# A change to a kernel

A Trainium2 kernel in raw Bass. Each change is traced through the code before it is run; then its result is given, and at the end why.

## The inputs

From the reference program:

~~~python
kernel_name = 'mk_vit_tower_d1_tok_img768_r4_d4f4e7'
~~~

The reference program's inputs, by name, type and shape:

~~~text
x: float32 [128, 3, 224, 224]
L0_tok_W_map: float32 [192, 768]
L0_tok_b_map: float32 [192]
L0_tok_class_token: float32 [1, 192]
L0_tok_ln_w: float32 [197, 192]
L0_tok_ln_b: float32 [197, 192]
L0_tok_Wq: float32 [12, 16, 16]
L0_tok_bq: float32 [12, 16]
L0_tok_Wk: float32 [12, 16, 16]
L0_tok_bk: float32 [12, 16]
L0_tok_Wv: float32 [12, 16, 16]
L0_tok_bv: float32 [12, 16]
L0_attn_w_attn: float32 [192, 576]
L0_attn_b_attn: float32 [576]
L0_attn_w_proj: float32 [192, 192]
L0_attn_b_proj: float32 [192]
L0_ffn_W1: float32 [128, 192]
L0_ffn_b1: float32 [128]
L0_ffn_W2: float32 [192, 128]
L0_ffn_b2: float32 [192]
L0_ffn_Wo: float32 [192, 192]
L0_ffn_bo: float32 [192]
L0_ffn_gamma: float32 [192]
L0_ffn_beta: float32 [192]
~~~

## The kernel

This version passes the check below. Parts that the changes do not touch are left out, as marked.

~~~python
from contextlib import ExitStack
import concourse.bass as bass
from concourse import mybir
F32 = mybir.dt.float32
BF16 = mybir.dt.bfloat16
ALU = mybir.AluOpType
ACT = mybir.ActivationFunctionType
AX = mybir.AxisListType
P = 128
IMGS = 2
S = 197
D = 192
HEADS = 12
DH = D // HEADS
DB = D - P
PIX = 768
CH = PIX // P
INNER = 128
LN_EPS = 1e-5
ROWS = [P, S - P]
COLS = [slice(0, P), slice(P, S)]
NT = 2 * IMGS
W = IMGS * S
PARTS = 3
SLOT_Q = [0, 0, 0, 1, 1, 2]
SLOT_K = [0, 1, 2, 0, 1, 0]
KS = len(SLOT_Q) * DH
KM = P - PARTS
QUADS = IMGS * HEADS // 4
STEPS = 4 * QUADS
HG = 8
_SIZES = [("wm", CH * D), ("pos", 2 * D), ("tokb", 2 * D), ("lnw", 2 * D), ("lnb", 2 * D),
# ... lines 33 to 35 left out
CONST = {}
_at = 0
for _name, _n in _SIZES:
    CONST[_name] = (_at, _n)
    _at += _n
NCONST = _at
JOBS = ([("ot1_0", "c1"), ("ot1_1", "c1"), ("mt2", "c2"), ("ot1_2", "c1"), ("ot1_3", "c1")]
        + [("emb_0", "e"), ("xt2_0", "c1"), ("xt2_1", "c1"), ("emb_1", "e")]
        + [(f"g2_{g}", "c1") for g in range(3)] + [("mean", "e"), ("var", "e"), ("", None)]
        + [("ot2_0", "c2"), ("ot2_1", "c2"), ("mt1", "a"), ("ot2_2", "c2"), ("ot2_3", "c2")]
        + [("v1_0", "a"), ("v1_1", "a"), ("xt1_0", "e"), ("xt1_1", "e"), ("at_0", "c2"), ("at_1", "c2")]
        + [("g1_0", "e"), ("g1_1", "e"), ("proj_0", "c2"), ("proj_1", "c2"), ("g1_2", "e")]
        + [("v2_0", "c1"), ("v2_1", "c1"), ("ft_0", "c2"), ("ft_1", "c2")]
        + [("up", "c2"), ("down_0", "c2"), ("down_1", "c2")])
AHEAD = 5
EMBED_MAXIMA = [(0, 3), (1, 0), (1, 3)]
SPILLS = 16 * 4 * PARTS
LOADS = 16 * 2 * 3
NBANK = 3
LENT = NBANK - 1
FIRST = 3
class Body:
    def __init__(self, i, units, before, passes, cores, full=False):
        self.i, self.before, self.passes, self.cores = i, before, passes, cores
        self.c1, self.c2, self.c3, self.a, self.e = (full or 0 <= i + k < units
                                                     for k in (0, -1, -2, 1, 2))
    def has(self, unit):
        return {"c1": self.c1, "c2": self.c2, "a": self.a, "e": self.e, None: False}[unit]
    def jobs_per_bank(self):
        n = [0] * NBANK
        for k, (_, unit) in enumerate(JOBS):
            n[k % NBANK] += self.has(unit)
        return n
    def job(self, name):
        done = list(self.before)
        for k, (other, unit) in enumerate(JOBS):
            done[k % NBANK] = done[k % NBANK] + int(self.has(unit))
            if other == name:
                return k % NBANK, done[k % NBANK]
        raise KeyError(name)
    def last(self, name):
        k = [other for other, _ in JOBS].index(name) % NBANK
        return k, self.before[k]
    def lent(self, s):
        stop = JOBS.index((f"ot{s + 1}_0", ("c1", "c2")[s]))
        return self.before[LENT] + sum(self.has(unit) for _, unit in JOBS[LENT:stop:NBANK])
    def after(self, times=1):
        return ([x + times * n for x, n in zip(self.before, self.jobs_per_bank())],
                self.passes + times * (self.c2 + self.a), self.cores + times * (self.c1 + self.c2))
def pipeline(eng, units, emit):
    before = ([0] * NBANK, 0, 0)
    for i in range(-2, FIRST):
        body = Body(i, units, *before)
        emit(body)
        before = body.after()
    loops = units - 2 - FIRST
    full = Body(FIRST, units, *before, full=True)
    with eng.Fori(FIRST, FIRST + loops) as i:
        t = i - FIRST
        emit(Body(i, units, [x + t * m for x, m in zip(before[0], full.jobs_per_bank())],
                  before[1] + t * 2, before[2] + t * 2, full=True))
    before = full.after(loops)
    for i in range(units - 2, units + 2):
        body = Body(i, units, *before)
        emit(body)
        before = body.after()
def above(value):
    return not isinstance(value, int) or value > 0
def vit_tower(nc: bass.Bass, x, consts, out):
    units = x.shape[0]
    scratch = [[nc.dram_tensor(f"parts_{o}{s}", (PARTS, DH * HEADS, W), BF16).ap() for o in "qk"]
               for s in (1, 2)]
    scratch_max = [nc.dram_tensor(f"parts_max{s}", (PARTS, HEADS, W), BF16).ap() for s in (1, 2)]
    with ExitStack() as ctx:
        def sb(name, shape, dt=F32):
            return ctx.enter_context(nc.sbuf_tensor(name, shape, dt))
        def bank(name):
            return ctx.enter_context(nc.psum_tensor(name, [P, 512], F32))
        def sem(name):
            return ctx.enter_context(nc.semaphore(name))
        def sem2(name):
            return [sem(f"{name}{s}") for s in (1, 2)]
        const = sb("const", [P, NCONST])
        def c(name, *split):
            at, n = CONST[name]
            v = const[:, at:at + n]
            return v.rearrange("p (a n) -> p a n", a=split[0]) if split else v
# ... lines 123 to 127 left out
        down_w = sb("down_w", [P, D])
        down_b = sb("down_b", [P, D])
        xin = sb("xin", [P, IMGS, CH, S])
        tok_next = sb("tok_next", [P, NT, D])
# ... lines 132 to 134 left out
        mv_img = sb("mv_img", [P, 2, IMGS, 2])
# ... lines 136 to 148 left out
        stack_q = [sb(f"stack_q{s}", [P, HEADS, W], BF16) for s in (1, 2)]
        stack_k = [sb(f"stack_k{s}", [P, HEADS, W], BF16) for s in (1, 2)]
# ... lines 151 to 155 left out
        probs = sb("probs", [P, 2, 2, 4, S])
        attT = sb("attT", [P, QUADS, S])
        rden = sb("rden", [P, NT, HEADS])
        att = sb("att", [P, NT, D])
        h1_next = sb("h1_next", [P, NT, D])
        h1 = sb("h1", [P, NT, D])
        mv = sb("mv", [P, NT, 2])
# ... lines 163 to 170 left out
        h2 = sb("h2", [P, NT, D])
        h2b = sb("h2b", [P, NT, D])
        hid = sb("hid", [P, IMGS, S])
        down = sb("down", [P, NT, D])
        y = sb("y", [P, NT, D])
        yn = sb("yn", [P, NT, D])
# ... lines 177 to 180 left out
        work = [bank(f"work{k}") for k in range(NBANK)]
# ... lines 182 to 184 left out
        parts_out = sem2("parts_out")
        stack_in = sem2("stack_in")
        mparts_out = sem2("mparts_out")
        mrows_in = sem2("mrows_in")
        stored = sem("stored")
        zeroed = sem("zeroed")
        set_up = sem("set_up")
        fold_full = sem("fold_full")
        fold_read = sem("fold_read")
        full = [sem(f"work_full{k}") for k in range(NBANK)]
        read = [sem(f"work_read{k}") for k in range(NBANK)]
        mx_full, mx_read = sem("mx_full"), sem("mx_read")
        sc_full, exp_done = sem("sc_full"), sem("exp_done")
# ... lines 198 to 213 left out
        y_done = sem("y_done")
        bsty_done, mvy_done = sem("bsty_done"), sem("mvy_done")
        rstdy_done, yn_done, yg_done = sem("rstdy_done"), sem("yn_done"), sem("yg_done")
        res_done = sem("res_done")
        def tiles():
            return [(2 * b + T, b, T, ROWS[T]) for b in range(IMGS) for T in range(2)]
        block = ctx.enter_context(nc.Block())
        @block.sync
        def _(sp):
            sp.dma_start(const[:, :], consts).then_inc(const_in, 16)
            def load_x(u):
                sp.dma_start(xin[:].rearrange("p b c s -> p (b c s)"),
                             x[u].rearrange("p b c s -> p (b c s)") if isinstance(u, int)
                             else x[bass.ds(u, 1)].rearrange("o p b c s -> (o p) (b c s)")
                             ).then_inc(x_in, 16)
            def spill_parts(s, u):
                for g in range(3):
                    sp.wait_ge(split_done[s], 3 * u + g + 1)
                    if g < 2:
                        pieces = [(scratch[s][g], 0, P, 0, HG)]
                    else:
                        pieces = [(scratch[s][0], 0, DB, HG, HEADS), (scratch[s][1], DB, P, HG, HEADS)]
                    for dram, p0, p1, h0, h1_ in pieces:
                        for part in range(PARTS):
                            sp.dma_start(dram[part].rearrange("(e h) w -> e h w", h=HEADS)[:, h0:h1_, :],
                                         parts[s][p0:p1, g, part, :]).then_inc(parts_out[s], 16)
            def load_stack(s, o, stack, slots):
                src = scratch[s][o].rearrange("a (e h) w -> a e (h w)", h=HEADS)
                for j0, j1 in ((0, 3), (3, 5), (5, 6)):
                    assert len(set(slots[j0:j1])) in (1, j1 - j0)
                    if slots[j0] == slots[j1 - 1]:
                        rows = src[slots[j0]:slots[j0] + 1].broadcast_to((j1 - j0, DH, HEADS * W))
                    else:
                        rows = src[slots[j0]:slots[j1 - 1] + 1]
                    sp.dma_start(stack[DH * j0:DH * j1, :, :].rearrange("p h w -> p (h w)"), rows
                                 ).then_inc(stack_in[s], 16)
            def spill_max(s, u):
                sp.wait_ge(msplit_done[s], u + 1)
                sp.dma_start(scratch_max[s].rearrange("a h w -> h a w"), mparts[s][:]
                             ).then_inc(mparts_out[s], 16)
            def load_max(s, u):
                sp.wait_ge(mparts_out[s], 16 * (u + 1))
                sp.dma_start(stack_q[s][KM:P, :, :], scratch_max[s]).then_inc(mrows_in[s], 16)
            def stacks_and_maxima(load, load_unit, core, rows, rows_unit):
                if load is not None:
                    sp.wait_ge(parts_out[load], SPILLS * (load_unit + 1))
                    if core is not None:
                        sp.wait_ge(sc_full, STEPS * (core + 1))
                    load_stack(load, 0, stack_q[load], SLOT_Q)
                    load_stack(load, 1, stack_k[load], SLOT_K)
                if rows is not None:
                    spill_max(rows, rows_unit)
                    load_max(rows, rows_unit)
            def body(B):
                i = B.i
                if B.e:
                    load_x(i + 2)
                if B.c3:
                    u = i - 2
                    sp.wait_ge(res_done, IMGS * (u + 1))
                    for T in range(2):
                        dst = (out[u] if isinstance(u, int)
                               else out[bass.ds(u, 1)].rearrange("o b s d -> (o b) s d"))
                        sp.dma_start(dst[:, COLS[T], :].rearrange("b s d -> s b d"),
                                     res[0:ROWS[T], T::2, :]).then_inc(stored, 16)
                stacks_and_maxima(0 if B.a else None, i + 1, B.cores if B.c1 else None,
                                  1 if B.c2 else None, i - 1)
                if B.c1:
                    spill_parts(1, i)
                stacks_and_maxima(1 if B.c1 else None, i, B.cores + int(B.c1) if B.c2 else None,
                                  0 if B.a else None, i + 1)
                if B.e:
                    spill_parts(0, i + 2)
            pipeline(nc.sync, units, body)
            sp.wait_ge(stored, 32 * units)
        @block.gpsimd
        def _(pool):
            pool.wait_ge(const_in, 16)
            pool.wait_ge(fold_read, 1)
            nc.gpsimd.tensor_tensor(pos_bias[:], c("pos", 2), c("tokb", 2), ALU.add).then_inc(set_up, 1)
            def split(B, s, u, groups):
                for g in groups:
                    k, count = B.job(f"g{s + 1}_{g}")
                    if g == 0 and above(SPILLS * u):
                        pool.wait_ge(parts_out[s], SPILLS * u)
                    pool.wait_ge(read[k], count)
                    nc.gpsimd.tensor_tensor(parts[s][:, g, 1, :], rest[s][:, g, :],
                                            ones[:].broadcast_to((P, W)),
                                            ALU.mult).then_inc(mid_done[s], 1)
                    pool.wait_ge(mid_done[s], 3 * u + g + 1)
                    nc.gpsimd.tensor_tensor(parts[s][:, g, 2, :], rest[s][:, g, :], parts[s][:, g, 1, :],
                                            ALU.subtract).then_inc(split_done[s], 1)
            def image(t, b):
                return t[:, 2 * b:2 * b + 2, :]
            def inverse_deviations(u, aggregated, eps_added, done):
                pool.wait_ge(aggregated, NT * (u + 1))
                nc.gpsimd.tensor_tensor(var_eps[:], mv[:, :, 1], eps[:], ALU.add).then_inc(eps_added, 1)
                pool.wait_ge(eps_added, u + 1)
                nc.gpsimd.tensor_tensor(rstd[:], var_eps[:], minus_half[:], ALU.pow).then_inc(done, 1)
            def body(B):
                i = B.i
                if B.c3:
                    u = i - 2
                    for b in range(IMGS):
                        k, count = B.last(f"down_{b}")
                        pool.wait_ge(read[k], count)
                        nc.gpsimd.tensor_tensor(image(y, b), image(down, b),
                                                down_b[:].unsqueeze(1).broadcast_to((P, 2, D)),
                                                ALU.add).then_inc(y_done, 1)
                    inverse_deviations(u, mvy_done, epsy_added, rstdy_done)
                    for b in range(IMGS):
                        pool.wait_ge(yn_done, NT * u + 2 * b + 2)
                        nc.gpsimd.tensor_tensor(image(yg, b), image(yn, b),
                                                c("gam").unsqueeze(1).broadcast_to((P, 2, D)),
                                                ALU.mult).then_inc(yg_done, 1)
                    if above(32 * u):
                        pool.wait_ge(stored, 32 * u)
                    for b in range(IMGS):
                        pool.wait_ge(yg_done, IMGS * u + b + 1)
                        nc.gpsimd.tensor_tensor(image(res, b), image(yg, b), image(h2b, b),
                                                ALU.add).then_inc(res_done, 1)
                if B.c1:
                    inverse_deviations(i, mv_done[0], eps_added[0], rstd_done[0])
                if B.a:
                    if B.c1:
                        pool.wait_ge(h1_done, IMGS * (i + 1))
                    nc.gpsimd.tensor_tensor(tok[:], tok_next[:], c("bv1").unsqueeze(1).broadcast_to((P, NT, D)),
                                            ALU.add).then_inc(tok_kept, 1)
                if B.c1:
                    split(B, 1, i, (0, 1, 2))
                if B.e:
# ... lines 345 to 355 left out
                    nc.gpsimd.tensor_tensor(rstd_img[:], var_img[:], minus_half[:, 0:IMGS],
                                            ALU.pow).then_inc(rstdimg_done, 1)
                    pool.wait_ge(rstdimg_done, i + 3)
                    for b in range(IMGS):
                        pool.wait_ge(xw_done, IMGS * (i + 2) + b + 1)
                        nc.gpsimd.tensor_tensor(image(xg, b), image(xw, b),
                                                rstd_img[:, b:b + 1].unsqueeze(2).broadcast_to((P, 2, D)),
                                                ALU.mult).then_inc(xg_done, 1)
                    for b in range(IMGS):
                        pool.wait_ge(xg_done, IMGS * (i + 2) + b + 1)
                        nc.gpsimd.tensor_tensor(image(xl, b), image(xg, b), lnb, ALU.add).then_inc(xl_done, 1)
                    split(B, 0, i + 2, (0, 1))
                if B.c2:
# ... lines 369 to 376 left out
                if B.c1:
                    pool.wait_ge(h1_done, IMGS * (i + 1))
                    nc.gpsimd.tensor_tensor(h1[:], h1_next[:], ones[:].unsqueeze(2).broadcast_to((P, NT, D)),
                                            ALU.mult).then_inc(h1_kept, 1)
            pipeline(nc.gpsimd, units, body)
        @block.scalar
        def _(act):
            act.wait_ge(const_in, 16)
            def exponentials(number):
                def evacuate_values(q):
                    act.wait_ge(av_full, QUADS * number + q + 1)
                    nc.scalar.copy(attT[:, q, :], av_bank[q % 2][:, 0:S]).then_inc(av_read, 1)
                for q in range(QUADS):
                    if above(QUADS * number + q - 1):
                        act.wait_ge(av_full, QUADS * number + q - 1)
                    for j in range(4):
                        hp, T = j // 2, j % 2
                        step = 4 * q + j
                        act.wait_ge(sc_full, STEPS * number + step + 1)
                        nc.scalar.activation(
                            probs[0:ROWS[T], q % 2, T, 2 * hp:2 * hp + 2, :],
                            sc_bank[step % 2][0:ROWS[T], 0:2 * S].rearrange("p (h s) -> p h s", h=2),
                            ACT.Exp, scale=float(DH) ** -0.5).then_inc(exp_done, 1)
                        if j == 0 and q >= 2:
                            evacuate_values(q - 2)
                evacuate_values(QUADS - 2)
                evacuate_values(QUADS - 1)
            def high_parts(B, s, u, groups):
                if 0 in groups and above(SPILLS * u):
                    act.wait_ge(parts_out[s], SPILLS * u)
                for g in groups:
                    k, n = B.job(f"g{s + 1}_{g}")
                    act.wait_ge(full[k], n)
                    nc.scalar.activation(parts[s][:, g, 0, :], work[k][:, 0:W], ACT.Identity,
                                         bias=group_b[s][:, g:g + 1]).then_inc(high_done[s], 1)
            def high_max(B, s, u):
                if above(16 * u):
                    act.wait_ge(mparts_out[s], 16 * u)
                k, n = B.job(f"mt{s + 1}")
                act.wait_ge(full[k], n)
                nc.scalar.mul(mparts[s][:, 0, :], work[k][0:HEADS, 0:W], -1.0)
                nc.scalar.mul(mneg[s][:], work[k][0:HEADS, 0:W], -1.0).then_inc(read[k], 1)
            def values(B, s):
                for b in range(IMGS):
                    k, n = B.job(f"v{s + 1}_{b}")
                    act.wait_ge(full[k], n)
                    for T in range(2):
                        R = ROWS[T]
                        last = nc.scalar.copy(
                            val[s][0:R, 2 * b + T, :, 0:DH],
                            work[k][0:R, T * D:(T + 1) * D].rearrange("p (h d) -> p h d", h=HEADS))
                    last.then_inc(read[k], 1)
            def evacuate(B, name, dst):
                for half, rows in enumerate((P, DB)):
                    k, n = B.job(f"{name}_{half}")
                    act.wait_ge(full[k], n)
                    nc.scalar.copy(dst[half][0:rows, :, :].rearrange("p b s -> p (b s)"),
                                   work[k][0:rows, 0:W]).then_inc(read[k], 1)
            def body(B):
                i = B.i
                if B.c1:
                    exponentials(B.cores)
                if B.c2:
                    high_max(B, 1, i - 1)
                if B.c1:
                    evacuate(B, "xt2", xT[1])
                    high_parts(B, 1, i, (0, 1, 2))
                if B.c2:
                    exponentials(B.cores + int(B.c1))
                if B.a:
                    high_max(B, 0, i + 1)
                    values(B, 0)
                if B.e:
                    evacuate(B, "xt1", xT[0])
                if B.c2:
                    evacuate(B, "at", aT)
                if B.e:
                    high_parts(B, 0, i + 2, (0, 1))
                    high_parts(B, 0, i + 2, (2,))
                if B.c1:
                    values(B, 1)
                if B.c2:
                    evacuate(B, "ft", fT)
                if B.c2:
                    k, n = B.job("up")
                    act.wait_ge(full[k], n)
                    nc.scalar.activation(hid[:].rearrange("p b s -> p (b s)"), work[k][:, 0:W],
                                         ACT.Relu).then_inc(read[k], 1)
                    u = i - 1
                    if above(IMGS * u):
                        act.wait_ge(y_done, IMGS * u)
                    for b in range(IMGS):
                        k, n = B.job(f"down_{b}")
                        act.wait_ge(full[k], n)
                        nc.scalar.copy(down[0:ROWS[0], 2 * b, :], work[k][0:ROWS[0], 0:D])
                        nc.scalar.copy(down[0:ROWS[1], 2 * b + 1, :],
                                       work[k][0:ROWS[1], D:2 * D]).then_inc(read[k], 1)
            pipeline(nc.scalar, units, body)
        @block.vector
        def _(dve):
            for s in range(2):
                nc.vector.memset(stack_k[s][KS:P, :, :], 1.0)
                nc.vector.memset(stack_q[s][KS:P, :, :], 0.0)
                nc.vector.memset(val[s][:, :, :, 0:DH], 0.0)
                nc.vector.memset(val[s][:, :, :, DH:2 * DH], 1.0)
            for t in (xT[0][1], xT[1][1], aT[1], fT[1]):
                nc.vector.memset(t[DB:P, :, :], 0.0)
            for t in (mv_img, mv, probs, tok_next, att, h2, down, yn):
                nc.vector.memset(t[:], 0.0)
            nc.vector.memset(eps[:], LN_EPS)
            nc.vector.memset(ones[:], 1.0)
            nc.vector.memset(minus_half[:], -0.5).then_inc(zeroed, 1)
            dve.wait_ge(zeroed, 1)
            for t in (xT[0][1], xT[1][1], aT[1], fT[1]):
                last = nc.vector.memset(t[DB:DB + 1, :, :], 1.0)
            last.then_inc(zeroed, 1)
            dve.wait_ge(const_in, 16)
            dve.wait_ge(fold_full, 2)
            nc.vector.tensor_copy(down_w[:], work[0][:, 0:D])
            nc.vector.tensor_copy(down_b[:], work[1][:, 0:D]).then_inc(fold_read, 1)
            dve.wait_ge(set_up, 1)
            def maxima(passes, step):
                q, j = divmod(step, 4)
                b, quad = divmod(q, QUADS // IMGS)
                hp, T = j // 2, j % 2
                h = 4 * quad + 2 * hp
                dve.wait_ge(mx_full, STEPS * passes + step + 1)
                nc.vector.tensor_reduce(
                    maxes[0:ROWS[T], 2 * b + T, h:h + 2],
                    mx_bank[step % 2][0:ROWS[T], 0:2 * S].rearrange("p (h s) -> p h s", h=2),
                    AX.X, ALU.max).then_inc(mx_read, 1)
            def normalise(B, s, u, b):
                for T, R in enumerate(ROWS):
                    n = 2 * b + T
                    k, count = B.job(f"ot{s + 1}_{n}")
                    dve.wait_ge(full[k], count)
                    nc.vector.reciprocal(
                        rden[0:R, n, :],
# ... lines 515 to 525 left out
            def max_rest(B, s, u):
                k, n = B.job(f"mt{s + 1}")
                dve.wait_ge(read[k], n)
                nc.vector.tensor_tensor(mrest[s][:], mneg[s][:], mparts[s][:, 0, :],
                                        ALU.subtract).then_inc(mrest_done[s], 1)
            def max_split(B, s, u):
                dve.wait_ge(mrest_done[s], u + 1)
                nc.vector.tensor_copy(mparts[s][:, 1, :], mrest[s][:]).then_inc(mmid_done[s], 1)
                dve.wait_ge(mmid_done[s], u + 1)
                nc.vector.tensor_tensor(mparts[s][:, 2, :], mrest[s][:], mparts[s][:, 1, :],
                                        ALU.subtract).then_inc(msplit_done[s], 1)
            def rests(B, s, u, groups):
                if 0 in groups and above(3 * u):
                    dve.wait_ge(split_done[s], 3 * u)
                for g in groups:
                    k, n = B.job(f"g{s + 1}_{g}")
                    dve.wait_ge(high_done[s], 3 * u + g + 1)
                    nc.vector.scalar_tensor_tensor(rest[s][:, g, :], work[k][:, 0:W],
                                                   group_b[s][:, g:g + 1], parts[s][:, g, 0, :],
                                                   ALU.add, ALU.subtract).then_inc(read[k], 1)
            def aggregate(stats_done, u, aggregate_tile, aggregated):
                dve.wait_ge(stats_done, NT * (u + 1))
                nc.vector.memset(spare[:], 0.0)
                for n, b, T, R in tiles():
                    aggregate_tile(n, b, T, R).then_inc(aggregated, 1)
            def row_statistics(src, u, stats_done, tiles_):
                for n, b, T, R in tiles_:
                    nc.vector.bn_stats(bst[0:R, n, :], src[0:R, n, :]).then_inc(stats_done, 1)
            def row_aggregates(u, stats_done, aggregated):
                aggregate(stats_done, u,
                          lambda n, b, T, R: nc.vector.bn_aggr(mv[0:R, n, :], bst[0:R, n, :]), aggregated)
            def row_norm(src, dst, done, tiles_):
                for n, b, T, R in tiles_:
                    nc.vector.tensor_scalar(dst[0:R, n, :], src[0:R, n, :], mv[0:R, n, 0:1],
                                            rstd[0:R, n:n + 1], ALU.subtract, ALU.mult).then_inc(done, 1)
            def output_rows(B, step):
                u = B.i - 2
                if step in (7, 9):
                    dve.wait_ge(y_done, IMGS * u + (step - 7) // 2 + 1)
                    row_statistics(y, u, bsty_done, tiles()[step - 7:step - 5])
                if step == 10:
                    row_aggregates(u, bsty_done, mvy_done)
                if step == STEPS - 1:
                    if above(IMGS * u):
                        dve.wait_ge(yg_done, IMGS * u)
                    dve.wait_ge(rstdy_done, u + 1)
                    row_norm(y, yn, yn_done, tiles())
            def embedded_images(B, step):
                i = B.i
                if step == 5:
                    k, count = B.job("mean")
                    dve.wait_ge(full[k], count)
                    nc.vector.tensor_copy(mean_img[:], work[k][:, 0:IMGS])
                    nc.vector.tensor_tensor(dev_img[:], mv_img[:, :, :, 0],
                                            work[k][:, 0:IMGS].unsqueeze(1).broadcast_to((P, 2, IMGS)),
                                            ALU.subtract).then_inc(read[k], 1)
                if step == 6:
                    k, count = B.job("mean")
                    dve.wait_ge(read[k], count)
                    nc.vector.tensor_tensor(sq_img[:], dev_img[:], dev_img[:], ALU.mult).then_inc(sq_done, 1)
                if step == 7:
                    dve.wait_ge(sq_done, i + 3)
                    nc.vector.tensor_tensor(e_img[:], sq_img[:], mv_img[:, :, :, 1],
                                            ALU.add).then_inc(e_done, 1)
                if step == 10:
                    k, count = B.job("var")
                    dve.wait_ge(full[k], count)
                    nc.vector.tensor_scalar(var_img[:], work[k][:, 0:IMGS], LN_EPS, None,
                                            ALU.add).then_inc(read[k], 1)
            def add_rows(B, name, b, dst, other):
                k, count = B.job(f"{name}_{b}")
                dve.wait_ge(full[k], count)
                for T in range(2):
                    R = ROWS[T]
                    last = nc.vector.tensor_tensor(dst[0:R, 2 * b + T, :], work[k][0:R, T * D:(T + 1) * D],
                                                   other(2 * b + T, T, R), ALU.add)
                last.then_inc(read[k], 1)
            def embedding(B, b):
                add_rows(B, "emb", b, tok_next, lambda n, T, R: pos_bias[0:R, T, :])
                k, count = B.job(f"emb_{b}")
                dve.wait_ge(read[k], count)
                for T in range(2):
                    n, R = 2 * b + T, ROWS[T]
                    nc.vector.bn_stats(bst1[0:R, n, :], tok_next[0:R, n, :]).then_inc(bst1_done, 1)
            def body(B):
# ... lines 611 to 616 left out
                if B.c1:
# ... lines 618 to 620 left out
                    for b in range(IMGS):
                        normalise(B, 0, i, b)
                        for n in (2 * b, 2 * b + 1):
                            k, count = B.job(f"ot1_{n}")
                            dve.wait_ge(read[k], count)
                        nc.vector.tensor_tensor(h1_next[:, 2 * b:2 * b + 2, :], att[:, 2 * b:2 * b + 2, :],
                                                tok[:, 2 * b:2 * b + 2, :], ALU.add).then_inc(h1_done, 1)
# ... lines 628 to 643 left out
                if B.e:
                    embedding(B, 1)
                    aggregate(bst1_done, i + 2,
                              lambda n, b, T, R: nc.vector.bn_aggr(mv_img[0:R, T, b, :], bst1[0:R, n, :]),
                              mvimg_done)
                if B.c1:
                    rests(B, 1, i, (0, 1, 2))
                for step in range(STEPS):
                    if B.a and step >= AHEAD:
                        maxima(B.passes + int(B.c2), step)
                    if B.e:
                        embedded_images(B, step)
                if B.c2:
                    normalise(B, 1, i - 1, 0)
                    normalise(B, 1, i - 1, 1)
                if B.a:
                    max_rest(B, 0, i + 1)
# ... lines 661 to 663 left out
                if B.c2:
# ... lines 665 to 668 left out
                    for b in range(IMGS):
                        add_rows(B, "proj", b, h2, lambda n, T, R: h1[0:R, n, :])
                        k, count = B.job(f"proj_{b}")
                        dve.wait_ge(read[k], count)
                        row_statistics(h2, u, bst_done[1], tiles()[2 * b:2 * b + 2])
                    row_aggregates(u, bst_done[1], mv_done[1])
# ... lines 675 to 687 left out
        def _(pe):
# ... lines 689 to 696 left out
            def begin(B, name):
                k, n = B.job(name)
                if above(n - 1):
                    pe.wait_ge(read[k], n - 1)
                return k, work[k]
            def was_read(B, name):
                k, n = B.job(name)
                pe.wait_ge(read[k], n)
            def step_of(step):
                q, j = divmod(step, 4)
                b, quad = divmod(q, QUADS // IMGS)
                return b, 4 * quad + 2 * (j // 2), j % 2
            def part(stack, rows, h, b, cols):
                return stack[0:rows, h, b * S + cols.start:b * S + cols.stop]
            def for_maxima(maxima, step):
                s, u, number = maxima
                b, h0, T = step_of(step)
                if step == 0:
                    pe.wait_ge(stack_in[s], LOADS * (u + 1))
                if above(STEPS * number + step - 1):
                    pe.wait_ge(mx_read, STEPS * number + step - 1)
                for h in (0, 1):
                    last = nc.tensor.matmul(
                        mx_bank[step % 2][0:ROWS[T], h * S:(h + 1) * S],
                        part(stack_q[s], KM, h0 + h, b, COLS[T]),
                        part(stack_k[s], KM, h0 + h, b, slice(0, S)), start=True, stop=True)
                last.then_inc(mx_full, 1)
# ... lines 724 to 760 left out
            def attention_rows(B, s, n):
                b, T = divmod(n, 2)
                k, ps = begin(B, f"ot{s + 1}_{n}")
                for quad in range(3):
                    last = nc.tensor.transpose(ps[0:ROWS[T], quad * P:(quad + 1) * P],
                                               attT[:, 3 * b + quad, COLS[T]], ident)
                last.then_inc(full[k], 1)
            def max_columns(B, s, passes):
                k, ps = begin(B, f"mt{s + 1}")
                pe.wait_ge(mx_read, STEPS * (passes + 1))
                for n, b, T, R in tiles():
                    last = nc.tensor.transpose(ps[0:HEADS, b * S + COLS[T].start:b * S + COLS[T].stop],
                                               maxes[0:R, n, :], ident[0:R, 0:R])
                last.then_inc(full[k], 1)
            def transposed(B, name, src, src_done):
                banks = [begin(B, f"{name}_{half}") for half in range(2)]
                for half, (k, ps) in enumerate(banks):
                    for n, b, T, R in tiles():
                        if half == 0:
                            src_done(n)
                        width = (P, DB)[half]
                        last = nc.tensor.transpose(ps[0:width, b * S + COLS[T].start:b * S + COLS[T].stop],
                                                   src[0:R, n, half * P:half * P + width],
                                                   ident[0:R, 0:R])
                    last.then_inc(full[k], 1)
            def groups(B, s, groups_):
                for g in groups_:
                    k, ps = begin(B, f"g{s + 1}_{g}")
                    halves = ([1] if g == 2 else [0]) if s == 0 else [0, 1]
                    for half in halves:
                        if g == 0 or (s == 0 and g == 2):
                            was_read(B, f"xt{2 if s else 1}_{half}")
                        last = nc.tensor.matmul(ps[:, 0:W], group_w[s][:, half, g * P:(g + 1) * P],
                                                xT[s][half][:].rearrange("p b s -> p (b s)"),
                                                start=half == halves[0], stop=half == halves[-1])
                    last.then_inc(full[k], 1)
            def rows_times(B, name, xT_, w):
                for b in range(IMGS):
                    k, ps = begin(B, f"{name}_{b}")
                    for T in range(2):
                        for half in range(len(xT_)):
                            last = nc.tensor.matmul(ps[0:ROWS[T], T * D:(T + 1) * D],
                                                    xT_[half][:, b, COLS[T]], w[half],
                                                    start=half == 0, stop=half == len(xT_) - 1)
                    last.then_inc(full[k], 1)
            def values_1(B):
                for b in range(IMGS):
                    k, ps = begin(B, f"v1_{b}")
                    for T in range(2):
                        for half, (c0, c1) in enumerate(((0, P), (P, D))):
                            last = nc.tensor.matmul(ps[0:ROWS[T], T * D + c0:T * D + c1],
                                                    xT[0][half][:, b, COLS[T]],
                                                    value_w[0][:, half, c0:c1], start=True, stop=True)
                    last.then_inc(full[k], 1)
            def image_sum(B, name, rhs):
                k, ps = begin(B, name)
                for T in range(2):
                    last = nc.tensor.matmul(ps[:, 0:IMGS], avg[0:ROWS[T], :], rhs(T),
                                            start=T == 0, stop=T == 1)
                last.then_inc(full[k], 1)
            def embed(B, b, maxima):
                if B.e:
                    k, ps = begin(B, f"emb_{b}")
                if maxima is not None:
                    for_maxima(maxima, 0)
                    for_maxima(maxima, 1)
                for T in range(2):
                    for ch in range(CH):
                        if B.e:
                            last = nc.tensor.matmul(ps[0:ROWS[T], T * D:(T + 1) * D],
                                                    xin[:, b, ch, COLS[T]], wm[:, ch, :],
                                                    start=ch == 0, stop=ch == CH - 1)
                        if maxima is not None and (T, ch) in EMBED_MAXIMA:
                            for_maxima(maxima, 2 + EMBED_MAXIMA.index((T, ch)))
                if B.e:
                    last.then_inc(full[k], 1)
            def whole_core(B, s, scores, maxima, between):
                core(scores, maxima, between)
                if scores is not None:
                    quads = QUADS * scores[2]
                    pe.wait_ge(av_read, quads + QUADS // IMGS)
                    attention_rows(B, s, 0)
                    times_values(scores, QUADS - 1, 0)
                    times_values(scores, QUADS - 1, 1)
                    attention_rows(B, s, 1)
                    pe.wait_ge(av_read, quads + QUADS)
                if maxima is not None:
                    max_columns(B, 1 - s, maxima[2])
                if scores is not None:
                    attention_rows(B, s, 2)
                    attention_rows(B, s, 3)
            def body(B):
                i = B.i
                maxima_2 = (0, i + 1, B.passes + int(B.c2)) if B.a else None
                whole_core(B, 0, (0, i, B.cores, B.lent(0)) if B.c1 else None, (1, i - 1, B.passes) if B.c2 else None,
                           lambda step: None)
                if B.e:
                    pe.wait_ge(x_in, 16 * (i + 3))
                    embed(B, 0, None)
                if B.c1:
                    transposed(B, "xt2", xn1, lambda n: pe.wait_ge(xn_done[0], NT * i + n + 1))
                if B.a:
                    embed(B, 1, maxima_2)
                elif B.e:
                    embed(B, 1, None)
                if B.c1:
                    groups(B, 1, (0, 1, 2))
                def image_sums(step):
                    if B.e and step == 0:
                        pe.wait_ge(mvimg_done, NT * (i + 3))
                        image_sum(B, "mean", lambda T: mv_img[0:ROWS[T], T, :, 0])
                    if B.e and step == 4:
                        pe.wait_ge(e_done, i + 3)
                        image_sum(B, "var", lambda T: e_img[0:ROWS[T], T, :])
                whole_core(B, 1, (1, i - 1, B.cores + int(B.c1), B.lent(1)) if B.c2 else None,
                           maxima_2, image_sums)
                if B.a:
                    values_1(B)
                if B.e:
                    transposed(B, "xt1", xl, lambda n: pe.wait_ge(xl_done, IMGS * (i + 2) + n // 2 + 1))
                if B.c2:
                    transposed(B, "at", att, lambda n: was_read(B, f"ot2_{n}"))
# ... lines 883 to 896 left out
                if B.c2:
                    u = i - 1
                    transposed(B, "ft", xn2, lambda n: pe.wait_ge(xn_done[1], NT * u + n + 1))
                if B.c1:
                    for_maxima(maxima_1, 2)
                if B.c2:
                    k, ps = begin(B, "up")
                    for half in range(2):
                        was_read(B, f"ft_{half}")
                        last = nc.tensor.matmul(ps[:, 0:W], up_w[:, half, :],
                                                fT[half][:].rearrange("p b s -> p (b s)"),
                                                start=half == 0, stop=half == 1)
                    last.then_inc(full[k], 1)
                if B.c1:
                    for_maxima(maxima_1, 3)
                if B.c2:
                    was_read(B, "up")
                    rows_times(B, "down", [hid], [down_w[:]])
                if B.c1:
                    for_maxima(maxima_1, 4)
            pipeline(nc.tensor, units, body)
def kernel(x, L0_tok_W_map, L0_tok_b_map, L0_tok_class_token, L0_tok_ln_w, L0_tok_ln_b, L0_tok_Wq,
           L0_tok_bq, L0_tok_Wk, L0_tok_bk, L0_tok_Wv, L0_tok_bv, L0_attn_w_attn, L0_attn_b_attn,
           L0_attn_w_proj, L0_attn_b_proj, L0_ffn_W1, L0_ffn_b1, L0_ffn_W2, L0_ffn_b2, L0_ffn_Wo,
# ... lines 921 to 931 left out
    def put(name, value):
        at, n = CONST[name]
        value = np.asarray(value)
        chunks = value[None] if value.ndim == 2 else value
        per = n // len(chunks)
        for k, v in enumerate(chunks):
            packed[:v.shape[0], at + k * per:at + k * per + v.shape[1]] = v
    def row_tiles(a):
        t = np.zeros((2, P, D), f32)
        t[0], t[1, :S - P] = a[:P], a[P:]
        return t
    def contraction(a, bias=None):
        t = np.zeros((2, P, a.shape[1]), f32)
        t[0], t[1, :DB] = a[:P], a[P:]
        if bias is not None:
            t[1, DB] = bias
        return t
    def blocks(w):
        t = np.zeros((D, D), f32)
        for h in range(HEADS):
            t[h * DH:(h + 1) * DH, h * DH:(h + 1) * DH] = w[h].T
        return t
    def grouped(q, k):
        def heads(a, h0, h1):
            a = a.reshape(a.shape[:-1] + (HEADS, DH))[..., h0:h1, :]
            return np.swapaxes(a, -1, -2).reshape(a.shape[:-2] + (-1,))
        return np.concatenate([heads(q, 0, HG), heads(k, 0, HG), heads(q, HG, HEADS),
                               heads(k, HG, HEADS)], axis=-1)
# ... lines 960 to 989 left out
    x_dram = nc.dram_tensor("x_dram", x_host.shape, F32, kind="ExternalInput").ap()
    const_dram = nc.dram_tensor("const_dram", packed.shape, F32, kind="ExternalInput").ap()
    out_dram = nc.dram_tensor("out_dram", (units, IMGS, S, D), F32, kind="ExternalOutput").ap()
# ... lines 993 to 996 left out
~~~

## The check

Each version is built for the chip and then run in the instruction-level simulator with its race detector on. The run must end, and the outputs must be finite and agree with the reference within bounds. A version can fail by a data race, a semaphore race, a deadlock, NaN or inf, wrong values, a read of memory that it has not written, or a refusal by the build. The simulator fills memory that was never written with NaN and refuses most reads of bytes that still belong to an earlier tile. The race detector takes semaphore waits and drains, with what follows from them, as order. Queue order serves between TensorE's matmuls and transposes, except in the row-tile case below; on another engine it does not order a compute instruction's write after an earlier compute instruction's read, whatever the distance. It also counts as data races, when nothing orders them, two engines on one PSUM bank and 32-partition quadrant, reads included; two matmuls from different row tiles of one tiling mode into one bank and quadrant; and two Pool instructions in which different Q7 cores both read or both write the same 16 partitions, the cores being counted from each operand's start partition. A wait on an engine's compute instruction covers its earlier compute instructions. Most reads of SBUF or PSUM bytes last written under another tensor's name are refused, padding included.

## Change 1, to the kernel above

~~~diff
--- before.py
+++ after.py
@@ -39,14 +39,14 @@
     CONST[_name] = (_at, _n)
     _at += _n
 NCONST = _at
-JOBS = ([("ot1_0", "c1"), ("ot1_1", "c1"), ("mt2", "c2"), ("ot1_2", "c1"), ("ot1_3", "c1")]
+JOBS = ([("down_0", "c3"), ("down_1", "c3"), ("", None), ("ot1_0", "c1"), ("ot1_1", "c1"), ("mt2", "c2"), ("ot1_2", "c1"), ("ot1_3", "c1")]
         + [("emb_0", "e"), ("xt2_0", "c1"), ("xt2_1", "c1"), ("emb_1", "e")]
         + [(f"g2_{g}", "c1") for g in range(3)] + [("mean", "e"), ("var", "e"), ("", None)]
         + [("ot2_0", "c2"), ("ot2_1", "c2"), ("mt1", "a"), ("ot2_2", "c2"), ("ot2_3", "c2")]
         + [("v1_0", "a"), ("v1_1", "a"), ("xt1_0", "e"), ("xt1_1", "e"), ("at_0", "c2"), ("at_1", "c2")]
         + [("g1_0", "e"), ("g1_1", "e"), ("proj_0", "c2"), ("proj_1", "c2"), ("g1_2", "e")]
         + [("v2_0", "c1"), ("v2_1", "c1"), ("ft_0", "c2"), ("ft_1", "c2")]
-        + [("up", "c2"), ("down_0", "c2"), ("down_1", "c2")])
+        + [("up", "c2")])
 AHEAD = 5
 EMBED_MAXIMA = [(0, 3), (1, 0), (1, 3)]
 SPILLS = 16 * 4 * PARTS
@@ -60,7 +60,7 @@
         self.c1, self.c2, self.c3, self.a, self.e = (full or 0 <= i + k < units
                                                      for k in (0, -1, -2, 1, 2))
     def has(self, unit):
-        return {"c1": self.c1, "c2": self.c2, "a": self.a, "e": self.e, None: False}[unit]
+        return {"c1": self.c1, "c2": self.c2, "c3": self.c3, "a": self.a, "e": self.e, None: False}[unit]
     def jobs_per_bank(self):
         n = [0] * NBANK
         for k, (_, unit) in enumerate(JOBS):
@@ -188,6 +188,7 @@
         mrows_in = sem2("mrows_in")
         stored = sem("stored")
         zeroed = sem("zeroed")
+        stacks_set = sem("stacks_set")
         set_up = sem("set_up")
         fold_full = sem("fold_full")
         fold_read = sem("fold_read")
@@ -288,8 +289,12 @@
             sp.wait_ge(stored, 32 * units)
         @block.gpsimd
         def _(pool):
+            for s in range(2):
+                nc.gpsimd.memset(stack_q[s][KS:P, :, :], 0.0)
+                nc.gpsimd.memset(stack_k[s][KS:P, :, :], 1.0).then_inc(stacks_set, 1)
             pool.wait_ge(const_in, 16)
-            pool.wait_ge(fold_read, 1)
+            pool.wait_ge(stacks_set, 2)
+            pool.wait_ge(zeroed, 2)
             nc.gpsimd.tensor_tensor(pos_bias[:], c("pos", 2), c("tokb", 2), ALU.add).then_inc(set_up, 1)
             def split(B, s, u, groups):
                 for g in groups:
@@ -314,8 +319,10 @@
                 i = B.i
                 if B.c3:
                     u = i - 2
+                    if isinstance(u, int) and u == 0:
+                        pool.wait_ge(fold_read, 1)
                     for b in range(IMGS):
-                        k, count = B.last(f"down_{b}")
+                        k, count = B.job(f"down_{b}")
                         pool.wait_ge(read[k], count)
                         nc.gpsimd.tensor_tensor(image(y, b), image(down, b),
                                                 down_b[:].unsqueeze(1).broadcast_to((P, 2, D)),
@@ -382,7 +389,16 @@
         @block.scalar
         def _(act):
             act.wait_ge(const_in, 16)
-            def exponentials(number):
+            def ffn_output(B, b):
+                u = B.i - 2
+                if b == 0 and above(IMGS * u):
+                    act.wait_ge(y_done, IMGS * u)
+                k, n = B.job(f"down_{b}")
+                act.wait_ge(full[k], n)
+                nc.scalar.copy(down[0:ROWS[0], 2 * b, :], work[k][0:ROWS[0], 0:D])
+                nc.scalar.copy(down[0:ROWS[1], 2 * b + 1, :],
+                               work[k][0:ROWS[1], D:2 * D]).then_inc(read[k], 1)
+            def exponentials(number, between):
                 def evacuate_values(q):
                     act.wait_ge(av_full, QUADS * number + q + 1)
                     nc.scalar.copy(attT[:, q, :], av_bank[q % 2][:, 0:S]).then_inc(av_read, 1)
@@ -399,6 +415,7 @@
                             ACT.Exp, scale=float(DH) ** -0.5).then_inc(exp_done, 1)
                         if j == 0 and q >= 2:
                             evacuate_values(q - 2)
+                        between(step)
                 evacuate_values(QUADS - 2)
                 evacuate_values(QUADS - 1)
             def high_parts(B, s, u, groups):
@@ -434,15 +451,26 @@
                                    work[k][0:rows, 0:W]).then_inc(read[k], 1)
             def body(B):
                 i = B.i
-                if B.c1:
-                    exponentials(B.cores)
+                def beside_1(step):
+                    if B.c3 and step in (2, 3):
+                        ffn_output(B, step - 2)
+                def beside_2(step):
+                    if B.c1 and step == 2:
+                        high_parts(B, 1, i, (2,))
+                if B.c1:
+                    exponentials(B.cores, beside_1)
+                elif B.c3:
+                    beside_1(2)
+                    beside_1(3)
                 if B.c2:
                     high_max(B, 1, i - 1)
                 if B.c1:
                     evacuate(B, "xt2", xT[1])
-                    high_parts(B, 1, i, (0, 1, 2))
-                if B.c2:
-                    exponentials(B.cores + int(B.c1))
+                    high_parts(B, 1, i, (0, 1))
+                if B.c2:
+                    exponentials(B.cores + int(B.c1), beside_2)
+                elif B.c1:
+                    beside_2(2)
                 if B.a:
                     high_max(B, 0, i + 1)
                     values(B, 0)
@@ -462,27 +490,17 @@
                     act.wait_ge(full[k], n)
                     nc.scalar.activation(hid[:].rearrange("p b s -> p (b s)"), work[k][:, 0:W],
                                          ACT.Relu).then_inc(read[k], 1)
-                    u = i - 1
-                    if above(IMGS * u):
-                        act.wait_ge(y_done, IMGS * u)
-                    for b in range(IMGS):
-                        k, n = B.job(f"down_{b}")
-                        act.wait_ge(full[k], n)
-                        nc.scalar.copy(down[0:ROWS[0], 2 * b, :], work[k][0:ROWS[0], 0:D])
-                        nc.scalar.copy(down[0:ROWS[1], 2 * b + 1, :],
-                                       work[k][0:ROWS[1], D:2 * D]).then_inc(read[k], 1)
             pipeline(nc.scalar, units, body)
         @block.vector
         def _(dve):
             for s in range(2):
-                nc.vector.memset(stack_k[s][KS:P, :, :], 1.0)
-                nc.vector.memset(stack_q[s][KS:P, :, :], 0.0)
                 nc.vector.memset(val[s][:, :, :, 0:DH], 0.0)
                 nc.vector.memset(val[s][:, :, :, DH:2 * DH], 1.0)
             for t in (xT[0][1], xT[1][1], aT[1], fT[1]):
                 nc.vector.memset(t[DB:P, :, :], 0.0)
-            for t in (mv_img, mv, probs, tok_next, att, h2, down, yn):
+            for t in (mv_img, mv, tok_next, att, h2, down, yn):
                 nc.vector.memset(t[:], 0.0)
+            nc.vector.memset(probs[64:P, :, 1, :, :], 0.0)
             nc.vector.memset(eps[:], LN_EPS)
             nc.vector.memset(ones[:], 1.0)
             nc.vector.memset(minus_half[:], -0.5).then_inc(zeroed, 1)
@@ -560,10 +578,10 @@
                                             rstd[0:R, n:n + 1], ALU.subtract, ALU.mult).then_inc(done, 1)
             def output_rows(B, step):
                 u = B.i - 2
-                if step in (7, 9):
-                    dve.wait_ge(y_done, IMGS * u + (step - 7) // 2 + 1)
-                    row_statistics(y, u, bsty_done, tiles()[step - 7:step - 5])
-                if step == 10:
+                if step in (14, 16):
+                    dve.wait_ge(y_done, IMGS * u + (step - 14) // 2 + 1)
+                    row_statistics(y, u, bsty_done, tiles()[step - 14:step - 12])
+                if step == 17:
                     row_aggregates(u, bsty_done, mvy_done)
                 if step == STEPS - 1:
                     if above(IMGS * u):
@@ -647,10 +665,12 @@
                               lambda n, b, T, R: nc.vector.bn_aggr(mv_img[0:R, T, b, :], bst1[0:R, n, :]),
                               mvimg_done)
                 if B.c1:
-                    rests(B, 1, i, (0, 1, 2))
+                    rests(B, 1, i, (0, 1))
                 for step in range(STEPS):
                     if B.a and step >= AHEAD:
                         maxima(B.passes + int(B.c2), step)
+                    if B.c1 and step == AHEAD + 2:
+                        rests(B, 1, i, (2,))
                     if B.e:
                         embedded_images(B, step)
                 if B.c2:
@@ -852,8 +872,13 @@
             def body(B):
                 i = B.i
                 maxima_2 = (0, i + 1, B.passes + int(B.c2)) if B.a else None
+                def ffn_output(step):
+                    if B.c3 and step == 1:
+                        k, n = B.last("up")
+                        pe.wait_ge(read[k], n)
+                        rows_times(B, "down", [hid], [down_w[:]])
                 whole_core(B, 0, (0, i, B.cores, B.lent(0)) if B.c1 else None, (1, i - 1, B.passes) if B.c2 else None,
-                           lambda step: None)
+                           ffn_output)
                 if B.e:
                     pe.wait_ge(x_in, 16 * (i + 3))
                     embed(B, 0, None)
@@ -864,16 +889,18 @@
                 elif B.e:
                     embed(B, 1, None)
                 if B.c1:
-                    groups(B, 1, (0, 1, 2))
-                def image_sums(step):
-                    if B.e and step == 0:
+                    groups(B, 1, (0, 1))
+                def work_2(step):
+                    if B.c1 and step == 1:
+                        groups(B, 1, (2,))
+                    if B.e and step == 2:
                         pe.wait_ge(mvimg_done, NT * (i + 3))
                         image_sum(B, "mean", lambda T: mv_img[0:ROWS[T], T, :, 0])
                     if B.e and step == 4:
                         pe.wait_ge(e_done, i + 3)
                         image_sum(B, "var", lambda T: e_img[0:ROWS[T], T, :])
                 whole_core(B, 1, (1, i - 1, B.cores + int(B.c1), B.lent(1)) if B.c2 else None,
-                           maxima_2, image_sums)
+                           maxima_2, work_2)
                 if B.a:
                     values_1(B)
                 if B.e:
@@ -909,9 +936,6 @@
                     last.then_inc(full[k], 1)
                 if B.c1:
                     for_maxima(maxima_1, 3)
-                if B.c2:
-                    was_read(B, "up")
-                    rows_times(B, "down", [hid], [down_w[:]])
                 if B.c1:
                     for_maxima(maxima_1, 4)
             pipeline(nc.tensor, units, body)
~~~

### Trace

1. The hunks in order.
 - `JOBS`: `down_0`/`down_1` move to the front under unit `c3`, followed by an empty job; `has` learns `c3`.
 - New semaphore `stacks_set`. Pool memsets rows 96 to 127 of `stack_q` and `stack_k`, then waits `stacks_set` 2 and `zeroed` 2 in place of `fold_read` 1. `fold_read` is waited at `u == 0`, and `B.last` becomes `B.job` for down.
 - ACT: down evacuation becomes `ffn_output` at core-0 steps 2 and 3; group 2 of `high_parts` moves to core-1 step 2.
 - DVE: stack memsets removed; the `probs` memset shrinks to `probs[64:P, :, 1, :, :]`; `output_rows` steps 7, 9, 10 become 14, 16, 17; `rests` group 2 runs at step 7.
 - PE: down matmuls at core-0 step 1; `g2_2` at core-1 step 1; `mean` at step 2; the old down block goes.

2. Bank numbering. The old list has 38 jobs, with up at 35 (bank 2), down at 36 and 37 (banks 0, 1). Now down stands at 0 and 1 (banks 0, 1), the empty job at 2, everything else is shifted by 3, and up stands at 38 (bank 2). Each bank keeps its sequence, with down counted one body later. `c3` at body i equals `c2` at i-1, so every unit still gets one down. In the loop, i starts at 3, where `c3` holds (u=1), and `full=True` counts it. The counts stay consistent.

3. `lent`. For s=0, `ot1_0` is at 3, and `JOBS[2:3:3]` is the empty job, giving `before[2]`. For s=1, `ot2_0` is at 18, and the slice takes 2, 5, 8, 11, 14, 17: empty, mt2, emb_0, emb_1, g2_2, empty. `has(None)` is False, so no count is invented.

4. PE down. Is `hid` complete? `B.last("up")` returns bank 2 and `before[2]`; up is the last bank-2 job of the previous body, so the wait is for ACT's Relu read. `begin` for down_0 waits for ft_0 (index 36, bank 0), and down_1 for ft_1 (bank 1). The next Relu into `hid` waits `full` of a later matmul; the Trainium skill's tensor-engine page says matmuls start and complete in program order, so the earlier down reads are over.

5. Drain bodies. At i=units+1 neither scores nor maxima exist. Is `between(1)` still called? `core` is left out. The printed base called `image_sums` at i=-2 with both None, and DVE's `embedded_images` needs that mean, so the hook must run without either operand. ACT has `elif B.c3: beside_1(2)`, `beside_1(3)`. At i=0, `c1` holds without `c2`, and `elif B.c1: beside_2(2)` serves.

6. ACT and Pool for down. First trip i=2, u=0: PE emits down at step 1; ACT reaches it after exponential step 2, needing only scores of step 2. It writes `down` after `y_done >= 2u` for u>0. Pool then waits the `B.job` count: the same nth read increment. Does Pool, blocked at its body start, hold back what PE needs? Core-0 scores use stacks split two bodies earlier, and `tok` was kept in the previous body; no cycle appears. `down_b` is covered by the wait at u=0, which is a plain int in body i=2.

7. `output_rows`. Step 14 gives y_done 2u+1 and `tiles()[0:2]`; step 16 gives 2u+2 and `tiles()[2:4]`; step 17 aggregates after `bsty_done >= 4(u+1)`. That wait covers earlier DVE reads of `mv`. Step 23 still waits `rstdy_done`. DVE stalled at 14 holds PE only when later maxima need `mx_read`, long after PE's step 1. No circular wait.

8. `g2_2` in the lent bank. Index 14 is bank 2, which is `LENT`. PE at core-1 step 1 waits for emb_1 (index 11, bank 2). ACT reads after exponential 2, DVE at step 7 after `high_done` and `maxima(7)`. With AHEAD 5, maxima 7 presumably belongs to core step 2, and its `mx_read` needs reads through step 5, done before DVE waits for mean. Mean at PE step 2 (index 15, bank 0) waits g2_0's read, done by the earlier `rests`. Var at step 4 (bank 1) waits `e_done` from DVE step 7, which needs only PE steps up to 2 and ACT step 2. This closes.

9. When is `lent(1)` waited? `times_values` and `core` are left out. The count goes in the scores tuple that `times_values` takes, and values of quad 0 need exponentials of steps 0 to 3, so a wait placed there falls after step 1 has issued `g2_2`. A wait at core entry would deadlock; the printed lines do not exclude it, but nothing points there.

10. Pool and SP behind `g2_2`. `split(B, 1, i, (0, 1, 2))` now stalls until DVE step 7. What DVE needs before that (mean, maxima on stack 0) comes from PE and SP work ahead of `spill_parts(1, i)`. Pool's `B.e` work follows, and PE's xt1 comes after core 1. No cycle.

11. Pool memsets. Rows 96:128 start at 96, so cores 0 and 1 write partitions that cores 6 and 7 serve in later full-width instructions. The GPSIMD page warns that successive Pool instructions are no barrier between cores; `pool.wait_ge(stacks_set, 2)` covers all four memsets. Users: the stack DMAs follow `split_done` from Pool; `load_max` rows 125 to 127 follow `msplit_done` from DVE, which waited `set_up`. Ordered.

12. `zeroed` 2 comes before DVE's `set_up` wait, so start-up cannot lock, and it covers `ones` and the padding. First users of work banks 0 and 1 after the fold are mean and var, which wait DVE results issued after the fold copies.

13. `probs`. T=0 is written over all 128 rows by ACT before any use; T=1 writes rows 0 to 68, and the memset covers 64 to 127. Four heads and all S columns are written per quad, so no padding row stays NaN. Start partition 64 with 64 rows is proper.

14. Forecast: no fault was found in the printed lines. The riskiest new access is `g2_2` in the lent bank inside core 1, closed by `begin`'s wait and by the `lent(1)` count that includes it; the remaining doubt is where the unseen `core` takes that wait. A pass is expected.

Verdict before the run: it passes the check (chance of passing: 82 in 100).

### Result

The version passed the check.

## Why change 1 passed

A near version failed with a data race:

~~~text
RaceCondition: Serialization hazard (Pool instruction with Q7 core 0 writing SBUF partitions 96-111 then Pool instruction with Q7 core 6 writing SBUF partitions 96-111): the earlier instruction is Pool instruction #8 and engine Pool is only synchronized with Pool instructions through #4 when the current instruction issues; two Q7 cores both reading, or both writing, the same 16 SBUF partitions at the same time can corrupt data and hang the Pool engine (seen on trn2 hardware). Make the Pool engine wait for the earlier instruction's completion before it issues the current one.
Earlier instruction:
[cut]
~~~

From that version to this one:

~~~diff
--- before.py
+++ after.py
@@ -294,4 +294,5 @@
                 nc.gpsimd.memset(stack_k[s][KS:P, :, :], 1.0).then_inc(stacks_set, 1)
             pool.wait_ge(const_in, 16)
+            pool.wait_ge(stacks_set, 2)
             pool.wait_ge(zeroed, 2)
             nc.gpsimd.tensor_tensor(pos_bias[:], c("pos", 2), c("tokb", 2), ALU.add).then_inc(set_up, 1)
~~~

The likeliest break is in Pool's new start-up memsets. `nc.gpsimd.memset(stack_q[s][KS:P, :, :], 0.0)` and its `stack_k` twin start at partition 96 (KS = 6 × 16), and Pool's cores are counted from the operand's start, so core 0 writes 96-111 and core 1 writes 112-127. The next Pool instruction, the `tensor_tensor` into `pos_bias[:]`, starts at partition 0, and there core 6 writes 96-111.

The GPSIMD page states that consecutive Pool instructions are no barrier between cores; the message adds the rule that decides, that two cores both reading or both writing the same 16 partitions must be separated by a wait on completion.

`pool.wait_ge(stacks_set, 2)` is that wait. Each of the two `stack_k` memsets increments once, and a wait on a compute instruction covers the engine's earlier compute instructions, so all four memsets are done.

The near version lacked only this line. It was refused for core 0 then core 6 writing 96-111, with Pool synchronized only through #4 when the earlier instruction was #8. The pair is likely the last memset and the `pos_bias` add, since the message's listing is cut. `pool.wait_ge(zeroed, 2)` stood in both versions: it orders DVE's work, not Pool's own. Before the change DVE did these memsets, so the hazard did not exist.

On a chip. No chip run of this version is shown, and a pass in the simulator leaves that open.

The trace in hindsight. The forecast was right. Step 11 decided it: it found the start at 96, the changed core map and the wait that covers all four memsets. Step 14 nevertheless ranked `g2_2` in the lent bank as the riskiest access; the near run shows the memsets broke first.

Steps 5, 8 and 9 rested on the left-out `core` and `times_values`: that the hook runs without operands, how far maxima run ahead, and where `lent(1)` is waited. The pass settles for the simulator that no deadlock follows from these.

To carry over. When setup writes move to Pool with an operand that starts at a partition other than 0, check that Pool waits for their completion before its next instruction in which different cores, counted from its own start partition, write the same 16 partitions.
